# First-chunk pipeline re-ordered: skewed branches, per-unit LayerNorm, three-pass aggregation, later weight and residual loads

A Trainium2 kernel in raw Bass, reviewed for correctness before it was run.

## The reference

~~~python
import numpy as np
import jax
import jax.numpy as jnp
def _softmax(x, axis=-1):
    return jax.nn.softmax(x, axis=axis)
def _gelu(x):
    return jax.nn.gelu(x, approximate=True)
def _silu(x):
    return jax.nn.silu(x)
def _sigmoid(x):
    return jax.nn.sigmoid(x)
def _layernorm(x, axis=-1, eps=1e-05):
    m = jnp.mean(x, axis=axis, keepdims=True)
    v = jnp.var(x, axis=axis, keepdims=True)
    return (x - m) / jnp.sqrt(v + eps)
def _scatter_add(tgt, idx, src, axis=0):
    return tgt.at[idx].add(src)
def _segment_sum(src, seg, n):
    return jax.ops.segment_sum(src, seg, n)
kernel_name = 'mk_adj_preln_d1_adj_r2_e95156'
def setup_inputs(seed: int=0):
    np.random.seed(seed)
    _w = jnp.asarray
    def _rec_inputs():
        import jax
        import jax.numpy as jnp
        _gk = jax.random.key(seed)
        x = -0.0005207 + 1.001 * jax.random.normal(jax.random.fold_in(_gk, 1), (4096, 128), jnp.float32)
        _w = (1.0 + jnp.arange(4096, dtype=jnp.float32)) ** (-0.5)
        _w = _w / _w.mean()
        _pij = jnp.clip(0.000488281 * _w[:, None] * _w[None, :], 0.0, 1.0)
        _a = jax.random.uniform(jax.random.fold_in(_gk, 2), (4096, 4096)) < _pij
        _a = jnp.logical_or(_a, jnp.eye(4096, dtype=bool))
        _af = _a.astype(jnp.float32)
        _af = _af * jax.random.uniform(jax.random.fold_in(_gk, 3), (4096, 4096), jnp.float32, 0.05, 1)
        adj = _af
        return (x, adj)
    x, adj = _rec_inputs()
    def _L0_gnn_setup():
        import jax, jax.numpy as jnp
        import numpy as np
        N = 4096
        D = 128
        L = 3
        def _cxin_conv(x, a, eps, W, b):
            ax = a @ x
            h = ax + (1.0 + eps[0]) * ax
            for i in range(L):
                h = jax.nn.relu(h @ W[i].T + b[i])
            return h
        key = jax.random.key(seed)
        ks = jax.random.split(key, 8)
        s = 1.0 / np.sqrt(D)
        return {'x1': jax.random.normal(ks[0], (N, D), jnp.float32), 'x2': jax.random.normal(ks[1], (N, D), jnp.float32), 'G1': jax.random.uniform(ks[2], (N, N), jnp.float32), 'G2': jax.random.uniform(ks[3], (N, N), jnp.float32), 'eps1': jnp.zeros((1,), jnp.float32), 'eps2': jnp.zeros((1,), jnp.float32), 'W1': jax.random.normal(ks[4], (L, D, D), jnp.float32) * s, 'b1': jnp.zeros((L, D), jnp.float32), 'W2': jax.random.normal(ks[5], (L, D, D), jnp.float32) * s, 'b2': jnp.zeros((L, D), jnp.float32), 'Wm': jax.random.normal(ks[6], (D, 2 * D), jnp.float32) * (1.0 / np.sqrt(2 * D)), 'bm': jnp.zeros((D,), jnp.float32)}
    _L0_gnn_all = _L0_gnn_setup()
    _L0_gnn_in = {k: v for k, v in _L0_gnn_all.items() if k in ('x2', 'eps1', 'eps2', 'W1', 'b1', 'W2', 'b2', 'Wm', 'bm')}
    del _L0_gnn_all
    return {'x': x, 'adj': adj, 'L0_gnn_x2': _L0_gnn_in['x2'], 'L0_gnn_eps1': _L0_gnn_in['eps1'], 'L0_gnn_eps2': _L0_gnn_in['eps2'], 'L0_gnn_W1': _L0_gnn_in['W1'], 'L0_gnn_b1': _L0_gnn_in['b1'], 'L0_gnn_W2': _L0_gnn_in['W2'], 'L0_gnn_b2': _L0_gnn_in['b2'], 'L0_gnn_Wm': _L0_gnn_in['Wm'], 'L0_gnn_bm': _L0_gnn_in['bm']}
def reference(x, adj, L0_gnn_x2, L0_gnn_eps1, L0_gnn_eps2, L0_gnn_W1, L0_gnn_b1, L0_gnn_W2, L0_gnn_b2, L0_gnn_Wm, L0_gnn_bm):
    import jax
    import jax.numpy as jnp
    def _L0_gnn_ref(x1, x2, G1, G2, eps1, eps2, W1, b1, W2, b2, Wm, bm):
        import jax, jax.numpy as jnp
        import numpy as np
        N = 4096
        D = 128
        L = 3
        def _cxin_conv(x, a, eps, W, b):
            ax = a @ x
            h = ax + (1.0 + eps[0]) * ax
            for i in range(L):
                h = jax.nn.relu(h @ W[i].T + b[i])
            return h
        out1 = _cxin_conv(x1, G1, eps1, W1, b1)
        out2 = _cxin_conv(x2, G2, eps2, W2, b2)
        merged = jnp.concatenate((out1, out2), axis=1)
        return merged @ Wm.T + bm
    h = jnp.maximum(_layernorm(x, axis=-1), 0.0)
    x = x + _L0_gnn_ref(h, L0_gnn_x2, adj, adj, L0_gnn_eps1, L0_gnn_eps2, L0_gnn_W1, L0_gnn_b1, L0_gnn_W2, L0_gnn_b2, L0_gnn_Wm, L0_gnn_bm)
    return x
_drawn_inputs = setup_inputs
def setup_inputs(seed=0):
    import zlib
    import numpy as np
    out = dict(_drawn_inputs(seed))
    spreads = {'L0_gnn_b1': (0.0, 0.1), 'L0_gnn_b2': (0.0, 0.1), 'L0_gnn_bm': (0.0, 0.1)}
    factors = {}
    for name, (base, spread) in spreads.items():
        noise = np.random.default_rng([zlib.crc32(name.encode()), seed]).standard_normal(out[name].shape)
        drawn = base * np.exp(spread * noise) if base else spread * noise
        out[name] = jnp.asarray(drawn.astype(out[name].dtype))
    for name, factor in factors.items():
        out[name] = (out[name] * factor).astype(out[name].dtype)
    return out
~~~

## The kernel before

This version passed the check below.

~~~python
from contextlib import ExitStack
import concourse.bass as bass
from concourse import mybir
def gnn_layer_kernel(nc, adj_tiles, x_tiles, x2_tiles, x_t, w_t, bias_t, eps, out_t):
    F32 = mybir.dt.float32
    F32R = mybir.dt.float32r
    ALU = mybir.AluOpType
    ACT = mybir.ActivationFunctionType
    UNITS_ALL, P, UNIT_COLS = adj_tiles.shape
    D = x_t.shape[0]
    N = x_t.shape[1]
    CW = 512
    JB = UNIT_COLS // CW
    CHUNKS = N // CW
    U = UNITS_ALL // CHUNKS
    BLOCKS = N // P
    RING = 4
    LAYERS = 3
    STEPS = LAYERS + 1
    MATS = 2 * LAYERS + 2
    LN_EPS = 1e-5
    BRANCH_ORDER = (1, 0)
    FIRST_BRANCH = BRANCH_ORDER[0]
    assert U % RING == 0 and U == 8
    FINE = 2
    FINE_SIGNALS = JB - 1
    GROUPS = [(0,), (1,), (2, 3), (4, 5), (6, 7)]
    X_SLOTS = 4
    WARM_UP = 16
    LAYER_AFTER = {1: 0, 3: 1, 5: 2}
    MERGE_AFTER = 6
    OPERAND_AFTER = {1: 0, 3: 1, 5: 2, 7: 3}
    with ExitStack() as ctx:
        def sb(name, shape, dt=F32):
            return ctx.enter_context(nc.sbuf_tensor(name, shape, dt))
        def bank(name):
            return ctx.enter_context(nc.psum_tensor(name, [P, CW], F32))
        def sem(name):
            return ctx.enter_context(nc.semaphore(name))
        adj_raw = sb("adj_raw", [P, RING, UNIT_COLS])
        adj_hi = sb("adj_hi", [P, RING, UNIT_COLS], F32R)
        adj_lo = sb("adj_lo", [P, RING, UNIT_COLS], F32R)
        feat_hi = sb("feat_hi", [P, 2, BLOCKS, D], F32R)
        feat_lo = sb("feat_lo", [P, 2, BLOCKS, D], F32R)
        x_rows = sb("x_rows", [P, X_SLOTS, JB, D])
        x2_rows = sb("x2_rows", [P, 2, JB, D])
        stats = sb("stats", [P, 2 * JB, 6])
        mean_var = sb("mean_var", [P, 2 * JB, 2])
        var_eps = sb("var_eps", [P, 2 * JB])
        std = sb("std", [P, 2 * JB])
        rstd0 = sb("rstd0", [P, 2 * JB])
        newton = sb("newton", [P, 2 * JB])
        rstd = sb("rstd", [P, 2 * JB])
        w_raw = sb("w_raw", [P, MATS, D])
        w_hi = sb("w_hi", [P, MATS, D], F32R)
        w_lo = sb("w_lo", [P, MATS, D], F32R)
        bias = sb("bias", [P, MATS - 1])
        eps_sb = sb("eps_sb", [P, 2])
        ax_scale = sb("ax_scale", [P, 2])
        root_of_zero = sb("root_of_zero", [P, 1])
        zeros = sb("zeros", [P, CW], mybir.dt.bfloat16)
        act_f = sb("act_f", [P, 2, CW])
        act_hi = sb("act_hi", [P, 2, CW], F32R)
        act_lo = sb("act_lo", [P, 2, CW], F32R)
        x_res = sb("x_res", [P, CW])
        y_sb = sb("y_sb", [P, CW])
        acc = [bank(f"acc{b}") for b in range(2)]
        hidden = [bank(f"hidden{b}") for b in range(2)]
        merged = bank("merged")
        raw_loaded = [sem(f"raw_loaded{s}") for s in range(RING)]
        fine_loaded = [sem(f"fine_loaded{s}") for s in range(FINE * FINE_SIGNALS)]
        x_loaded = [sem(f"x_loaded{s}") for s in range(X_SLOTS)]
        x2_loaded = [sem(f"x2_loaded{s}") for s in range(2)]
        w_loaded = sem("w_loaded")
        bias_loaded = sem("bias_loaded")
        eps_loaded = sem("eps_loaded")
        res_loaded = sem("res_loaded")
        out_stored = sem("out_stored")
        hi_made = sem("hi_made")
        lo_made = sem("lo_made")
        fine_hi_made = sem("fine_hi_made")
        fine_lo_made = sem("fine_lo_made")
        zeros_made = sem("zeros_made")
        unit_used = sem("unit_used")
        stats_step = sem("stats_step")
        var_made = sem("var_made")
        std_made = sem("std_made")
        rstd_made = sem("rstd_made")
        norm_made = sem("norm_made")
        feat1_hi_made = sem("feat1_hi_made")
        relu_made = sem("relu_made")
        feat2_hi_made = sem("feat2_hi_made")
        feat1_lo_made = sem("feat1_lo_made")
        feat2_lo_made = sem("feat2_lo_made")
        w_hi_made = sem("w_hi_made")
        w_lo_made = sem("w_lo_made")
        scale_made = sem("scale_made")
        first_acc_done = sem("first_acc_done")
        hidden_done = [sem(f"hidden_done{b}") for b in range(2)]
        act_hi_made = [sem(f"act_hi_made{b}") for b in range(2)]
        act_f_made = [sem(f"act_f_made{b}") for b in range(2)]
        act_lo_made = [sem(f"act_lo_made{b}") for b in range(2)]
        merged_done = sem("merged_done")
        y_made = sem("y_made")
        def f32(ap):
            return ap.bitcast(F32)
        block = ctx.enter_context(nc.Block())
        @block.sync
        def _(sp):
            def load_unit(c, u):
                if not (isinstance(c, int) and c * U + u < RING):
                    sp.wait_ge(lo_made, c * U + (u + 1 - RING))
                sp.dma_start(adj_raw[:, u % RING, :], adj_tiles[c * U + u]).then_inc(raw_loaded[u % RING], 16)
            def load_x(u):
                if u >= X_SLOTS:
                    sp.wait_ge(feat1_lo_made, u + 1 - X_SLOTS)
                sp.dma_start(x_rows[:, u % X_SLOTS], x_tiles[u]).then_inc(x_loaded[u % X_SLOTS], 16)
            for group in GROUPS:
                for u in group:
                    load_x(u)
                for u in group:
                    if u >= 2:
                        sp.wait_ge(feat2_lo_made, u - 1)
                    sp.dma_start(x2_rows[:, u % 2], x2_tiles[u]).then_inc(x2_loaded[u % 2], 16)
                    if u < FINE:
                        for j in range(JB):
                            cols = slice(j * CW, (j + 1) * CW)
                            done = fine_loaded[u * FINE_SIGNALS + j] if j < FINE_SIGNALS else raw_loaded[u]
                            sp.dma_start(adj_raw[:, u, cols], adj_tiles[u][:, cols]).then_inc(done, 16)
                    else:
                        load_unit(0, u)
                    if u == 3:
                        sp.dma_start(w_raw[:, :, :], w_t).then_inc(w_loaded, 16)
                        sp.dma_start(bias[:, :], bias_t).then_inc(bias_loaded, 16)
                        sp.dma_start(eps_sb[:, :], eps.partition_broadcast(P)).then_inc(eps_loaded, 16)
            with sp.Fori(1, CHUNKS) as c:
                for u in range(U):
                    load_unit(c, u)
        @block.gpsimd
        def _(pool):
            pool.dma_start(x_res[:, :], x_t[:, 0:CW]).then_inc(res_loaded, 16)
            for u in range(U):
                rows = slice(u * JB, (u + 1) * JB)
                pool.wait_ge(x2_loaded[u % 2], 16 * (u // 2 + 1))
                pool.wait_ge(feat2_hi_made, u + 1)
                nc.gpsimd.tensor_tensor(feat_lo[:, 1, rows, :], x2_rows[:, u % 2], f32(feat_hi[:, 1, rows, :]),
                                        ALU.subtract).then_inc(feat2_lo_made, 1)
                pool.wait_ge(feat1_hi_made, u + 1)
                pool.wait_ge(relu_made, u + 1)
                nc.gpsimd.tensor_tensor(feat_lo[:, 0, rows, :], x_rows[:, u % X_SLOTS], f32(feat_hi[:, 0, rows, :]),
                                        ALU.subtract).then_inc(feat1_lo_made, 1)
            with pool.Fori(0, CHUNKS - 1) as c:
                pool.wait_ge(y_made, c + 1)
                pool.dma_start(out_t[:, bass.ds(c * CW, CW)], y_sb[:, :]).then_inc(out_stored, 16)
                pool.wait_ge(out_stored, 16 * (c + 1))
                pool.dma_start(x_res[:, :], x_t[:, bass.ds(c * CW + CW, CW)]).then_inc(res_loaded, 16)
            pool.wait_ge(y_made, CHUNKS)
            pool.dma_start(out_t[:, N - CW:N], y_sb[:, :]).then_inc(out_stored, 16)
            pool.wait_ge(out_stored, 16 * CHUNKS)
        @block.scalar
        def _(act):
            def high_of_unit(c, u):
                act.wait_ge(raw_loaded[u % RING], 16 * (c * (U // RING) + (u // RING + 1)))
                if not (isinstance(c, int) and c * U + u < RING):
                    act.wait_ge(unit_used, c * U + (u + 1 - RING))
                nc.scalar.activation(adj_hi[:, u % RING, :], adj_raw[:, u % RING, :], ACT.Copy).then_inc(hi_made, 1)
            def operand(m, k):
                for b in BRANCH_ORDER:
                    if k == 0:
                        if b == FIRST_BRANCH:
                            act.wait_ge(first_acc_done, m + 1)
                        else:
                            act.wait_ge(unit_used, m * U + U)
                        src, kw = acc[b], dict(func=ACT.Identity, scale=ax_scale[:, b:b + 1])
                    else:
                        act.wait_ge(hidden_done[b], m * LAYERS + k)
                        src, kw = hidden[b], dict(func=ACT.Relu, bias=bias[:, b * LAYERS + k - 1:b * LAYERS + k])
                    nc.scalar.activation(act_hi[:, b, :], src[:, :], **kw).then_inc(act_hi_made[b], 1)
                    nc.scalar.activation(act_f[:, b, :], src[:, :], **kw).then_inc(act_f_made[b], 1)
            def fine_high(u, j):
                cols = slice(j * CW, (j + 1) * CW)
                last = j == FINE_SIGNALS
                act.wait_ge(raw_loaded[u] if last else fine_loaded[u * FINE_SIGNALS + j], 16)
                nc.scalar.activation(adj_hi[:, u, cols], adj_raw[:, u, cols], ACT.Copy).then_inc(
                    hi_made if last else fine_hi_made, 1)
            def high_of_x2(u):
                act.wait_ge(x2_loaded[u % 2], 16 * (u // 2 + 1))
                nc.scalar.activation(feat_hi[:, 1, u * JB:(u + 1) * JB, :], x2_rows[:, u % 2],
                                     ACT.Copy).then_inc(feat2_hi_made, 1)
            def std_of_group(g):
                n = len(GROUPS[g]) * JB
                act.wait_ge(var_made, g + 1)
                nc.scalar.activation(std[:, 0:n], var_eps[:, 0:n], ACT.Sqrt).then_inc(std_made, 1)
            def rectify(u):
                act.wait_ge(norm_made, u + 1)
                xs = x_rows[:, u % X_SLOTS]
                nc.scalar.activation(feat_hi[:, 0, u * JB:(u + 1) * JB, :], xs, ACT.Relu).then_inc(feat1_hi_made, 1)
                nc.scalar.activation(xs, xs, ACT.Relu).then_inc(relu_made, 1)
            act.wait_ge(zeros_made, 1)
            nc.scalar.activation(root_of_zero[:, :], zeros[:, 0:1], ACT.Sqrt)
            for u in range(FINE):
                high_of_x2(u)
                std_of_group(u)
                for j in range(JB):
                    fine_high(u, j)
                    if j == JB // 2:
                        rectify(u)
            for u in range(FINE, U):
                g = [u in group for group in GROUPS].index(True)
                high_of_x2(u)
                if u == FINE:
                    std_of_group(g)
                high_of_unit(0, u)
                if u == GROUPS[g][-1] and g + 1 < len(GROUPS):
                    std_of_group(g + 1)
                rectify(u)
                if u == 5:
                    act.wait_ge(w_loaded, 16)
                    nc.scalar.activation(w_hi[:, :, :], w_raw[:, :, :], ACT.Copy).then_inc(w_hi_made, 1)
            act.wait_ge(bias_loaded, 16)
            act.wait_ge(scale_made, 1)
            with act.Fori(1, CHUNKS) as c:
                for u in range(U):
                    high_of_unit(c, u)
                    if u in OPERAND_AFTER:
                        operand(c - 1, OPERAND_AFTER[u])
            for k in range(STEPS):
                operand(CHUNKS - 1, k)
        @block.vector
        def _(dve):
            chain = [0]
            def step(ins):
                chain[0] += 1
                ins.then_inc(stats_step, 1)
                dve.wait_ge(stats_step, chain[0])
            def low_of_unit(c, u):
                dve.wait_ge(raw_loaded[u % RING], 16 * (c * (U // RING) + (u // RING + 1)))
                dve.wait_ge(hi_made, c * U + (u + 1))
                if not (isinstance(c, int) and c * U + u < RING):
                    dve.wait_ge(unit_used, c * U + (u + 1 - RING))
                nc.vector.tensor_tensor(adj_lo[:, u % RING, :], adj_raw[:, u % RING, :], f32(adj_hi[:, u % RING, :]),
                                        ALU.subtract).then_inc(lo_made, 1)
            def low_of_operand(m, k):
                for b in BRANCH_ORDER:
                    dve.wait_ge(act_hi_made[b], m * STEPS + (k + 1))
                    dve.wait_ge(act_f_made[b], m * STEPS + (k + 1))
                    nc.vector.tensor_tensor(act_lo[:, b, :], act_f[:, b, :], f32(act_hi[:, b, :]),
                                            ALU.subtract).then_inc(act_lo_made[b], 1)
            def result(m):
                dve.wait_ge(merged_done, m + 1)
                dve.wait_ge(res_loaded, 16 * (m + 1))
                nc.vector.scalar_tensor_tensor(y_sb[:, :], merged[:, :], bias[:, MATS - 2:MATS - 1], x_res[:, :],
                                               ALU.add, ALU.add).then_inc(y_made, 1)
            def variances(g):
                for i, u in enumerate(GROUPS[g]):
                    dve.wait_ge(x_loaded[u % X_SLOTS], 16 * (u // X_SLOTS + 1))
                    for j in range(JB):
                        last = nc.vector.bn_stats(stats[:, i * JB + j, :], x_rows[:, u % X_SLOTS, j, :])
                step(last)
                n = len(GROUPS[g]) * JB
                for j in range(n):
                    last = nc.vector.bn_aggr(mean_var[:, j, :], stats[:, j, :])
                step(last)
                nc.vector.tensor_scalar(var_eps[:, 0:n], mean_var[:, 0:n, 1], LN_EPS, None,
                                        ALU.add).then_inc(var_made, 1)
            def normalize(g):
                n = len(GROUPS[g]) * JB
                r0, nt, v = rstd0[:, 0:n], newton[:, 0:n], var_eps[:, 0:n]
                dve.wait_ge(std_made, g + 1)
                step(nc.vector.reciprocal(r0, std[:, 0:n]))
                step(nc.vector.tensor_tensor(nt, r0, r0, ALU.mult))
                step(nc.vector.scalar_tensor_tensor(nt, nt, -0.5, v, ALU.mult, ALU.mult))
                step(nc.vector.scalar_tensor_tensor(rstd[:, 0:n], nt, 1.5, r0, ALU.add, ALU.mult))
                for i, u in enumerate(GROUPS[g]):
                    for j in range(JB):
                        xs = x_rows[:, u % X_SLOTS, j, :]
                        k = i * JB + j
                        last = nc.vector.tensor_scalar(xs, xs, mean_var[:, k, 0:1], rstd[:, k:k + 1],
                                                       ALU.subtract, ALU.mult)
                    last.then_inc(norm_made, 1)
            def fine_low(u):
                for j in range(JB):
                    cols = slice(j * CW, (j + 1) * CW)
                    last = j == FINE_SIGNALS
                    if last:
                        dve.wait_ge(raw_loaded[u], 16)
                        dve.wait_ge(hi_made, u + 1)
                    else:
                        dve.wait_ge(fine_loaded[u * FINE_SIGNALS + j], 16)
                        dve.wait_ge(fine_hi_made, u * FINE_SIGNALS + j + 1)
                    nc.vector.tensor_tensor(adj_lo[:, u, cols], adj_raw[:, u, cols], f32(adj_hi[:, u, cols]),
                                            ALU.subtract).then_inc(lo_made if last else fine_lo_made, 1)
            nc.vector.memset(zeros[:, :], 0.0).then_inc(zeros_made, 1)
            for u in range(FINE):
                variances(u)
                normalize(u)
                fine_low(u)
            variances(FINE)
            normalize(FINE)
            for g in range(FINE, len(GROUPS)):
                first, second = GROUPS[g]
                low_of_unit(0, first)
                if g + 1 < len(GROUPS):
                    variances(g + 1)
                low_of_unit(0, second)
                if g + 1 < len(GROUPS):
                    normalize(g + 1)
            dve.wait_ge(eps_loaded, 16)
            dve.wait_ge(bias_loaded, 16)
            nc.vector.tensor_scalar(ax_scale[:, :], eps_sb[:, :], 1.0, 1.0, ALU.add, ALU.add).then_inc(scale_made, 1)
            dve.wait_ge(w_loaded, 16)
            dve.wait_ge(w_hi_made, 1)
            nc.vector.tensor_tensor(w_lo[:, :, :], w_raw[:, :, :], f32(w_hi[:, :, :]),
                                    ALU.subtract).then_inc(w_lo_made, 1)
            with dve.Fori(1, CHUNKS) as c:
                for u in range(U):
                    low_of_unit(c, u)
                    if u in OPERAND_AFTER:
                        low_of_operand(c - 1, OPERAND_AFTER[u])
                result(c - 1)
            for k in range(STEPS):
                low_of_operand(CHUNKS - 1, k)
            result(CHUNKS - 1)
        @block.tensor
        def _(pe):
            def product(out, lhs_hi, lhs_lo, rhs_hi, rhs_lo, start, stop, lo_ready=None):
                nc.tensor.matmul(out, lhs_lo, rhs_hi, start=start, stop=False)
                nc.tensor.matmul(out, lhs_hi, rhs_hi, start=False, stop=False)
                if lo_ready is not None:
                    pe.wait_ge(*lo_ready)
                return nc.tensor.matmul(out, lhs_hi, rhs_lo, start=False, stop=stop)
            def aggregate(c, u):
                s = u % RING
                fine = isinstance(c, int) and u < FINE
                if not fine:
                    pe.wait_ge(hi_made, c * U + (u + 1))
                for b in BRANCH_ORDER:
                    if isinstance(c, int):
                        pe.wait_ge(feat2_hi_made if b else feat1_hi_made, u + 1)
                        pe.wait_ge(feat2_lo_made if b else feat1_lo_made, u + 1)
                    elif u == 0:
                        pe.wait_ge(act_f_made[b], (c - 1) * STEPS + 1)
                    for j in range(JB):
                        blk = u * JB + j
                        cols = slice(j * CW, (j + 1) * CW)
                        lo_ready = None
                        if fine and b == FIRST_BRANCH:
                            if j < FINE_SIGNALS:
                                pe.wait_ge(fine_hi_made, u * FINE_SIGNALS + j + 1)
                                lo_ready = (fine_lo_made, u * FINE_SIGNALS + j + 1)
                            else:
                                pe.wait_ge(hi_made, u + 1)
                                lo_ready = (lo_made, u + 1)
                        elif j == 0:
                            lo_ready = (lo_made, c * U + (u + 1))
                        last = product(acc[b][:, :], feat_hi[:, b, blk, :], feat_lo[:, b, blk, :],
                                       adj_hi[:, s, cols], adj_lo[:, s, cols],
                                       start=(u == 0 and j == 0), stop=(u == U - 1 and j == JB - 1),
                                       lo_ready=lo_ready)
                    if u == U - 1 and b == FIRST_BRANCH:
                        last.then_inc(first_acc_done, 1)
                last.then_inc(unit_used, 1)
            def layer(m, l):
                for b in BRANCH_ORDER:
                    w = b * LAYERS + l
                    pe.wait_ge(act_hi_made[b], m * STEPS + (l + 1))
                    pe.wait_ge(act_f_made[b], m * STEPS + (l + 1))
                    product(hidden[b][:, :], w_hi[:, w, :], w_lo[:, w, :], act_hi[:, b, :], act_lo[:, b, :],
                            start=True, stop=True,
                            lo_ready=(act_lo_made[b], m * STEPS + (l + 1))).then_inc(hidden_done[b], 1)
            def merge(m):
                for b in BRANCH_ORDER:
                    w = 2 * LAYERS + b
                    pe.wait_ge(act_hi_made[b], m * STEPS + STEPS)
                    last = product(merged[:, :], w_hi[:, w, :], w_lo[:, w, :], act_hi[:, b, :], act_lo[:, b, :],
                                   start=(b == BRANCH_ORDER[0]), stop=(b == BRANCH_ORDER[1]), lo_ready=(act_lo_made[b], m * STEPS + STEPS))
                last.then_inc(merged_done, 1)
            pe.wait_ge(zeros_made, 1)
            for _ in range(WARM_UP):
                nc.tensor.matmul(merged[:, :], zeros[:, 0:P], zeros[:, :], start=True, stop=True)
            for u in range(U):
                aggregate(0, u)
            pe.wait_ge(w_hi_made, 1)
            pe.wait_ge(w_lo_made, 1)
            with pe.Fori(1, CHUNKS) as c:
                for u in range(U):
                    aggregate(c, u)
                    if u in LAYER_AFTER:
                        layer(c - 1, LAYER_AFTER[u])
                    if u == MERGE_AFTER:
                        merge(c - 1)
            for l in range(LAYERS):
                layer(CHUNKS - 1, l)
            merge(CHUNKS - 1)
def kernel(x, adj, L0_gnn_x2, L0_gnn_eps1, L0_gnn_eps2, L0_gnn_W1, L0_gnn_b1, L0_gnn_W2, L0_gnn_b2, L0_gnn_Wm,
           L0_gnn_bm):
    import numpy as np
    import concourse.bacc as bacc
    from concourse import mybir
    from concourse.bass_utils import run_bass_kernel_spmd
    P, CW, JB = 128, 512, 4
    x, adj, x2 = np.asarray(x), np.asarray(adj), np.asarray(L0_gnn_x2)
    n, d = x.shape
    units = n // (P * JB)
    def rows(a):
        return np.ascontiguousarray(a.reshape(units, JB, P, d).transpose(0, 2, 1, 3))
    adj_tiles = adj.reshape(n // CW, CW, units, JB, P).transpose(0, 2, 4, 3, 1)
    ins = {
        "adj_tiles": adj_tiles.reshape(n // CW * units, P, JB * CW),
        "x_tiles": rows(x),
        "x2_tiles": rows(x2),
        "x_t": x.T,
        "w_t": np.concatenate([np.asarray(L0_gnn_W1).transpose(2, 0, 1), np.asarray(L0_gnn_W2).transpose(2, 0, 1),
                               np.asarray(L0_gnn_Wm).reshape(d, 2, d).transpose(2, 1, 0)], axis=1),
        "bias_t": np.concatenate([np.asarray(L0_gnn_b1), np.asarray(L0_gnn_b2),
                                  np.asarray(L0_gnn_bm).reshape(1, d)]).T,
        "eps": np.concatenate([np.asarray(L0_gnn_eps1), np.asarray(L0_gnn_eps2)]),
    }
    ins = {k: np.ascontiguousarray(v) for k, v in ins.items()}
    nc = bacc.Bacc("TRN2", target_bir_lowering=False, num_devices=1)
    aps = {k: nc.dram_tensor(k, v.shape, mybir.dt.from_np(v.dtype), kind="ExternalInput").ap() for k, v in ins.items()}
    out_t = nc.dram_tensor("out_t", (d, n), mybir.dt.float32, kind="ExternalOutput").ap()
    gnn_layer_kernel(nc, out_t=out_t, **aps)
    r = run_bass_kernel_spmd(nc, [ins], core_ids=[0])
    return r.results[0]["out_t"].T
~~~

## The change

The change shortens the start of the kernel by bringing the second branch's operands and the adjacency in ahead of `x`, and by running the LayerNorm branch one unit behind the branch that needs no normalisation. Statistics are handled per unit instead of in groups, three units are now split in fine column pieces, and the weight and residual loads move later. Each unit's aggregation runs as three passes (high·high, low·high, high·low), so TensorE can start before the low parts exist.

~~~diff
--- before.py
+++ after.py
@@ -21,13 +21,12 @@
     LN_EPS = 1e-5
     BRANCH_ORDER = (1, 0)
     FIRST_BRANCH = BRANCH_ORDER[0]
     assert U % RING == 0 and U == 8
-    FINE = 2
+    FINE = 3
     FINE_SIGNALS = JB - 1
-    GROUPS = [(0,), (1,), (2, 3), (4, 5), (6, 7)]
     X_SLOTS = 4
-    WARM_UP = 16
+    WARM_UP = 8
     LAYER_AFTER = {1: 0, 3: 1, 5: 2}
     MERGE_AFTER = 6
     OPERAND_AFTER = {1: 0, 3: 1, 5: 2, 7: 3}
     with ExitStack() as ctx:
@@ -43,15 +42,15 @@
         feat_hi = sb("feat_hi", [P, 2, BLOCKS, D], F32R)
         feat_lo = sb("feat_lo", [P, 2, BLOCKS, D], F32R)
         x_rows = sb("x_rows", [P, X_SLOTS, JB, D])
         x2_rows = sb("x2_rows", [P, 2, JB, D])
-        stats = sb("stats", [P, 2 * JB, 6])
-        mean_var = sb("mean_var", [P, 2 * JB, 2])
-        var_eps = sb("var_eps", [P, 2 * JB])
-        std = sb("std", [P, 2 * JB])
-        rstd0 = sb("rstd0", [P, 2 * JB])
-        newton = sb("newton", [P, 2 * JB])
-        rstd = sb("rstd", [P, 2 * JB])
+        stats = sb("stats", [P, JB, 6])
+        mean_var = sb("mean_var", [P, JB, 2])
+        var_eps = sb("var_eps", [P, JB])
+        std = sb("std", [P, JB])
+        rstd0 = sb("rstd0", [P, JB])
+        newton = sb("newton", [P, JB])
+        rstd = sb("rstd", [P, JB])
         w_raw = sb("w_raw", [P, MATS, D])
         w_hi = sb("w_hi", [P, MATS, D], F32R)
         w_lo = sb("w_lo", [P, MATS, D], F32R)
         bias = sb("bias", [P, MATS - 1])
@@ -114,32 +113,29 @@
             def load_x(u):
                 if u >= X_SLOTS:
                     sp.wait_ge(feat1_lo_made, u + 1 - X_SLOTS)
                 sp.dma_start(x_rows[:, u % X_SLOTS], x_tiles[u]).then_inc(x_loaded[u % X_SLOTS], 16)
-            for group in GROUPS:
-                for u in group:
-                    load_x(u)
-                for u in group:
-                    if u >= 2:
-                        sp.wait_ge(feat2_lo_made, u - 1)
-                    sp.dma_start(x2_rows[:, u % 2], x2_tiles[u]).then_inc(x2_loaded[u % 2], 16)
-                    if u < FINE:
-                        for j in range(JB):
-                            cols = slice(j * CW, (j + 1) * CW)
-                            done = fine_loaded[u * FINE_SIGNALS + j] if j < FINE_SIGNALS else raw_loaded[u]
-                            sp.dma_start(adj_raw[:, u, cols], adj_tiles[u][:, cols]).then_inc(done, 16)
-                    else:
-                        load_unit(0, u)
-                    if u == 3:
-                        sp.dma_start(w_raw[:, :, :], w_t).then_inc(w_loaded, 16)
-                        sp.dma_start(bias[:, :], bias_t).then_inc(bias_loaded, 16)
-                        sp.dma_start(eps_sb[:, :], eps.partition_broadcast(P)).then_inc(eps_loaded, 16)
+            for u in range(U):
+                if u >= 2:
+                    sp.wait_ge(feat2_lo_made, u - 1)
+                sp.dma_start(x2_rows[:, u % 2], x2_tiles[u]).then_inc(x2_loaded[u % 2], 16)
+                if u < FINE:
+                    for j in range(JB):
+                        cols = slice(j * CW, (j + 1) * CW)
+                        done = fine_loaded[u * FINE_SIGNALS + j] if j < FINE_SIGNALS else raw_loaded[u]
+                        sp.dma_start(adj_raw[:, u, cols], adj_tiles[u][:, cols]).then_inc(done, 16)
+                else:
+                    load_unit(0, u)
+                load_x(u)
+                if u == U - 2:
+                    sp.dma_start(w_raw[:, :, :], w_t).then_inc(w_loaded, 16)
+                    sp.dma_start(bias[:, :], bias_t).then_inc(bias_loaded, 16)
+                    sp.dma_start(eps_sb[:, :], eps.partition_broadcast(P)).then_inc(eps_loaded, 16)
             with sp.Fori(1, CHUNKS) as c:
                 for u in range(U):
                     load_unit(c, u)
         @block.gpsimd
         def _(pool):
-            pool.dma_start(x_res[:, :], x_t[:, 0:CW]).then_inc(res_loaded, 16)
             for u in range(U):
                 rows = slice(u * JB, (u + 1) * JB)
                 pool.wait_ge(x2_loaded[u % 2], 16 * (u // 2 + 1))
                 pool.wait_ge(feat2_hi_made, u + 1)
@@ -148,8 +144,9 @@
                 pool.wait_ge(feat1_hi_made, u + 1)
                 pool.wait_ge(relu_made, u + 1)
                 nc.gpsimd.tensor_tensor(feat_lo[:, 0, rows, :], x_rows[:, u % X_SLOTS], f32(feat_hi[:, 0, rows, :]),
                                         ALU.subtract).then_inc(feat1_lo_made, 1)
+            pool.dma_start(x_res[:, :], x_t[:, 0:CW]).then_inc(res_loaded, 16)
             with pool.Fori(0, CHUNKS - 1) as c:
                 pool.wait_ge(y_made, c + 1)
                 pool.dma_start(out_t[:, bass.ds(c * CW, CW)], y_sb[:, :]).then_inc(out_stored, 16)
                 pool.wait_ge(out_stored, 16 * (c + 1))
@@ -186,38 +183,35 @@
             def high_of_x2(u):
                 act.wait_ge(x2_loaded[u % 2], 16 * (u // 2 + 1))
                 nc.scalar.activation(feat_hi[:, 1, u * JB:(u + 1) * JB, :], x2_rows[:, u % 2],
                                      ACT.Copy).then_inc(feat2_hi_made, 1)
-            def std_of_group(g):
-                n = len(GROUPS[g]) * JB
-                act.wait_ge(var_made, g + 1)
-                nc.scalar.activation(std[:, 0:n], var_eps[:, 0:n], ACT.Sqrt).then_inc(std_made, 1)
+            def std_of_x(u):
+                act.wait_ge(var_made, u + 1)
+                nc.scalar.activation(std[:, :], var_eps[:, :], ACT.Sqrt).then_inc(std_made, 1)
             def rectify(u):
                 act.wait_ge(norm_made, u + 1)
                 xs = x_rows[:, u % X_SLOTS]
                 nc.scalar.activation(feat_hi[:, 0, u * JB:(u + 1) * JB, :], xs, ACT.Relu).then_inc(feat1_hi_made, 1)
                 nc.scalar.activation(xs, xs, ACT.Relu).then_inc(relu_made, 1)
             act.wait_ge(zeros_made, 1)
             nc.scalar.activation(root_of_zero[:, :], zeros[:, 0:1], ACT.Sqrt)
-            for u in range(FINE):
+            for u in range(U):
                 high_of_x2(u)
-                std_of_group(u)
-                for j in range(JB):
-                    fine_high(u, j)
-                    if j == JB // 2:
-                        rectify(u)
-            for u in range(FINE, U):
-                g = [u in group for group in GROUPS].index(True)
-                high_of_x2(u)
-                if u == FINE:
-                    std_of_group(g)
-                high_of_unit(0, u)
-                if u == GROUPS[g][-1] and g + 1 < len(GROUPS):
-                    std_of_group(g + 1)
-                rectify(u)
-                if u == 5:
-                    act.wait_ge(w_loaded, 16)
-                    nc.scalar.activation(w_hi[:, :, :], w_raw[:, :, :], ACT.Copy).then_inc(w_hi_made, 1)
+                if u < FINE:
+                    for j in range(JB):
+                        fine_high(u, j)
+                        if u >= 1 and j == 0:
+                            std_of_x(u - 1)
+                        if u >= 1 and j == 2:
+                            rectify(u - 1)
+                else:
+                    std_of_x(u - 1)
+                    high_of_unit(0, u)
+                    rectify(u - 1)
+            std_of_x(U - 1)
+            rectify(U - 1)
+            act.wait_ge(w_loaded, 16)
+            nc.scalar.activation(w_hi[:, :, :], w_raw[:, :, :], ACT.Copy).then_inc(w_hi_made, 1)
             act.wait_ge(bias_loaded, 16)
             act.wait_ge(scale_made, 1)
             with act.Fori(1, CHUNKS) as c:
                 for u in range(U):
@@ -250,35 +244,29 @@
                 dve.wait_ge(merged_done, m + 1)
                 dve.wait_ge(res_loaded, 16 * (m + 1))
                 nc.vector.scalar_tensor_tensor(y_sb[:, :], merged[:, :], bias[:, MATS - 2:MATS - 1], x_res[:, :],
                                                ALU.add, ALU.add).then_inc(y_made, 1)
-            def variances(g):
-                for i, u in enumerate(GROUPS[g]):
-                    dve.wait_ge(x_loaded[u % X_SLOTS], 16 * (u // X_SLOTS + 1))
-                    for j in range(JB):
-                        last = nc.vector.bn_stats(stats[:, i * JB + j, :], x_rows[:, u % X_SLOTS, j, :])
+            def variances(u):
+                dve.wait_ge(x_loaded[u % X_SLOTS], 16 * (u // X_SLOTS + 1))
+                for j in range(JB):
+                    last = nc.vector.bn_stats(stats[:, j, :], x_rows[:, u % X_SLOTS, j, :])
                 step(last)
-                n = len(GROUPS[g]) * JB
-                for j in range(n):
+                for j in range(JB):
                     last = nc.vector.bn_aggr(mean_var[:, j, :], stats[:, j, :])
                 step(last)
-                nc.vector.tensor_scalar(var_eps[:, 0:n], mean_var[:, 0:n, 1], LN_EPS, None,
-                                        ALU.add).then_inc(var_made, 1)
-            def normalize(g):
-                n = len(GROUPS[g]) * JB
-                r0, nt, v = rstd0[:, 0:n], newton[:, 0:n], var_eps[:, 0:n]
-                dve.wait_ge(std_made, g + 1)
-                step(nc.vector.reciprocal(r0, std[:, 0:n]))
+                nc.vector.tensor_scalar(var_eps[:, :], mean_var[:, :, 1], LN_EPS, None, ALU.add).then_inc(var_made, 1)
+            def normalize(u):
+                r0, nt = rstd0[:, :], newton[:, :]
+                dve.wait_ge(std_made, u + 1)
+                step(nc.vector.reciprocal(r0, std[:, :]))
                 step(nc.vector.tensor_tensor(nt, r0, r0, ALU.mult))
-                step(nc.vector.scalar_tensor_tensor(nt, nt, -0.5, v, ALU.mult, ALU.mult))
-                step(nc.vector.scalar_tensor_tensor(rstd[:, 0:n], nt, 1.5, r0, ALU.add, ALU.mult))
-                for i, u in enumerate(GROUPS[g]):
-                    for j in range(JB):
-                        xs = x_rows[:, u % X_SLOTS, j, :]
-                        k = i * JB + j
-                        last = nc.vector.tensor_scalar(xs, xs, mean_var[:, k, 0:1], rstd[:, k:k + 1],
-                                                       ALU.subtract, ALU.mult)
-                    last.then_inc(norm_made, 1)
+                step(nc.vector.scalar_tensor_tensor(nt, nt, -0.5, var_eps[:, :], ALU.mult, ALU.mult))
+                step(nc.vector.scalar_tensor_tensor(rstd[:, :], nt, 1.5, r0, ALU.add, ALU.mult))
+                for j in range(JB):
+                    xs = x_rows[:, u % X_SLOTS, j, :]
+                    last = nc.vector.tensor_scalar(xs, xs, mean_var[:, j, 0:1], rstd[:, j:j + 1],
+                                                   ALU.subtract, ALU.mult)
+                last.then_inc(norm_made, 1)
             def fine_low(u):
                 for j in range(JB):
                     cols = slice(j * CW, (j + 1) * CW)
                     last = j == FINE_SIGNALS
@@ -290,22 +278,15 @@
                         dve.wait_ge(fine_hi_made, u * FINE_SIGNALS + j + 1)
                     nc.vector.tensor_tensor(adj_lo[:, u, cols], adj_raw[:, u, cols], f32(adj_hi[:, u, cols]),
                                             ALU.subtract).then_inc(lo_made if last else fine_lo_made, 1)
             nc.vector.memset(zeros[:, :], 0.0).then_inc(zeros_made, 1)
-            for u in range(FINE):
+            for u in range(U):
+                if u < FINE:
+                    fine_low(u)
+                else:
+                    low_of_unit(0, u)
                 variances(u)
                 normalize(u)
-                fine_low(u)
-            variances(FINE)
-            normalize(FINE)
-            for g in range(FINE, len(GROUPS)):
-                first, second = GROUPS[g]
-                low_of_unit(0, first)
-                if g + 1 < len(GROUPS):
-                    variances(g + 1)
-                low_of_unit(0, second)
-                if g + 1 < len(GROUPS):
-                    normalize(g + 1)
             dve.wait_ge(eps_loaded, 16)
             dve.wait_ge(bias_loaded, 16)
             nc.vector.tensor_scalar(ax_scale[:, :], eps_sb[:, :], 1.0, 1.0, ALU.add, ALU.add).then_inc(scale_made, 1)
             dve.wait_ge(w_loaded, 16)
@@ -322,45 +303,49 @@
                 low_of_operand(CHUNKS - 1, k)
             result(CHUNKS - 1)
         @block.tensor
         def _(pe):
-            def product(out, lhs_hi, lhs_lo, rhs_hi, rhs_lo, start, stop, lo_ready=None):
-                nc.tensor.matmul(out, lhs_lo, rhs_hi, start=start, stop=False)
-                nc.tensor.matmul(out, lhs_hi, rhs_hi, start=False, stop=False)
-                if lo_ready is not None:
-                    pe.wait_ge(*lo_ready)
+            def product(out, lhs_hi, lhs_lo, rhs_hi, rhs_lo, start, stop, lo_ready):
+                nc.tensor.matmul(out, lhs_hi, rhs_hi, start=start, stop=False)
+                nc.tensor.matmul(out, lhs_lo, rhs_hi, start=False, stop=False)
+                pe.wait_ge(*lo_ready)
                 return nc.tensor.matmul(out, lhs_hi, rhs_lo, start=False, stop=stop)
-            def aggregate(c, u):
+            def aggregate(c, u, b):
                 s = u % RING
-                fine = isinstance(c, int) and u < FINE
+                first_chunk = isinstance(c, int)
+                fine = first_chunk and u < FINE and b == FIRST_BRANCH
+                if first_chunk:
+                    pe.wait_ge(feat2_hi_made if b else feat1_hi_made, u + 1)
+                elif u == 0:
+                    pe.wait_ge(act_f_made[b], (c - 1) * STEPS + 1)
                 if not fine:
                     pe.wait_ge(hi_made, c * U + (u + 1))
-                for b in BRANCH_ORDER:
-                    if isinstance(c, int):
-                        pe.wait_ge(feat2_hi_made if b else feat1_hi_made, u + 1)
-                        pe.wait_ge(feat2_lo_made if b else feat1_lo_made, u + 1)
-                    elif u == 0:
-                        pe.wait_ge(act_f_made[b], (c - 1) * STEPS + 1)
-                    for j in range(JB):
-                        blk = u * JB + j
-                        cols = slice(j * CW, (j + 1) * CW)
-                        lo_ready = None
-                        if fine and b == FIRST_BRANCH:
-                            if j < FINE_SIGNALS:
-                                pe.wait_ge(fine_hi_made, u * FINE_SIGNALS + j + 1)
-                                lo_ready = (fine_lo_made, u * FINE_SIGNALS + j + 1)
-                            else:
-                                pe.wait_ge(hi_made, u + 1)
-                                lo_ready = (lo_made, u + 1)
-                        elif j == 0:
-                            lo_ready = (lo_made, c * U + (u + 1))
-                        last = product(acc[b][:, :], feat_hi[:, b, blk, :], feat_lo[:, b, blk, :],
-                                       adj_hi[:, s, cols], adj_lo[:, s, cols],
-                                       start=(u == 0 and j == 0), stop=(u == U - 1 and j == JB - 1),
-                                       lo_ready=lo_ready)
-                    if u == U - 1 and b == FIRST_BRANCH:
-                        last.then_inc(first_acc_done, 1)
-                last.then_inc(unit_used, 1)
+                for j in range(JB):
+                    if fine and j < FINE_SIGNALS:
+                        pe.wait_ge(fine_hi_made, u * FINE_SIGNALS + j + 1)
+                    elif fine:
+                        pe.wait_ge(hi_made, u + 1)
+                    nc.tensor.matmul(acc[b][:, :], feat_hi[:, b, u * JB + j, :], adj_hi[:, s, j * CW:(j + 1) * CW],
+                                     start=(u == 0 and j == 0), stop=False)
+                if first_chunk:
+                    pe.wait_ge(feat2_lo_made if b else feat1_lo_made, u + 1)
+                for j in range(JB):
+                    nc.tensor.matmul(acc[b][:, :], feat_lo[:, b, u * JB + j, :], adj_hi[:, s, j * CW:(j + 1) * CW],
+                                     start=False, stop=False)
+                if not fine:
+                    pe.wait_ge(lo_made, c * U + (u + 1))
+                for j in range(JB):
+                    if fine and j < FINE_SIGNALS:
+                        pe.wait_ge(fine_lo_made, u * FINE_SIGNALS + j + 1)
+                    elif fine:
+                        pe.wait_ge(lo_made, u + 1)
+                    last = nc.tensor.matmul(acc[b][:, :], feat_hi[:, b, u * JB + j, :],
+                                            adj_lo[:, s, j * CW:(j + 1) * CW],
+                                            start=False, stop=(u == U - 1 and j == JB - 1))
+                if b != FIRST_BRANCH:
+                    last.then_inc(unit_used, 1)
+                elif u == U - 1:
+                    last.then_inc(first_acc_done, 1)
             def layer(m, l):
                 for b in BRANCH_ORDER:
                     w = b * LAYERS + l
                     pe.wait_ge(act_hi_made[b], m * STEPS + (l + 1))
@@ -378,14 +363,18 @@
             pe.wait_ge(zeros_made, 1)
             for _ in range(WARM_UP):
                 nc.tensor.matmul(merged[:, :], zeros[:, 0:P], zeros[:, :], start=True, stop=True)
             for u in range(U):
-                aggregate(0, u)
+                aggregate(0, u, BRANCH_ORDER[0])
+                if u >= 1:
+                    aggregate(0, u - 1, BRANCH_ORDER[1])
+            aggregate(0, U - 1, BRANCH_ORDER[1])
             pe.wait_ge(w_hi_made, 1)
             pe.wait_ge(w_lo_made, 1)
             with pe.Fori(1, CHUNKS) as c:
                 for u in range(U):
-                    aggregate(c, u)
+                    for b in BRANCH_ORDER:
+                        aggregate(c, u, b)
                     if u in LAYER_AFTER:
                         layer(c - 1, LAYER_AFTER[u])
                     if u == MERGE_AFTER:
                         merge(c - 1)
~~~

## The check

The check is the build for the chip, then a run in the instruction-level simulator with its race detector on. The run must end, and the outputs must be finite and agree with the reference within bounds. The ways it can end:

A. it passes
B. a data race: two accesses to the same memory (SBUF, PSUM or DRAM) that nothing orders, a PSUM bank conflict among them
C. a semaphore race: a wait that different increments can meet, or an increment or clear that is not ordered with a wait and can change what the wait sees
D. deadlock or hang: instructions wait on each other for ever, whether the build finds the cycle, the simulator stops, or the run times out
E. NaN or inf turns up in an output or on the way
F. wrong values: finite, but they differ from the reference by more than the check allows
G. a read of memory that was never written or still holds another tile's data, or an access out of bounds
H. the build refuses the kernel: no space, an operand or instruction that the hardware rules do not allow, or a check of the builder such as low-precision accumulation
I. the chip stops the program with an error

## The review, before the run

**Ring slots of `adj_raw`, `adj_hi`, `adj_lo`.** In chunk 0 TensorE runs branch 1 of unit u, then branch 0 of unit u-1. `unit_used` rises only under `if b != FIRST_BRANCH`, on the last matmul of branch 0, which is the later reader of that unit. ScalarE's `high_of_unit(0, 4)` waits for `unit_used` >= 1, so `aggregate(0, 0, 1)` and `aggregate(0, 0, 0)` have both finished with slot 0. Branch 0 waited on `lo_made`, so VectorE's read of `adj_hi` is covered too. The refill of `adj_raw` waits on `lo_made` >= 1, and the subtract behind that count waited for the high copy. Chunk 0 ends with `unit_used` = 8, which chunk 1's `c * U + (u + 1 - RING)` = 5, 6, … expects.

**Fine pieces.** `FINE = 3` is below `RING = 4`. `fine_loaded` grows to 9, and `fine_hi_made` and `fine_lo_made` each reach 9 from a single engine in order. Branch 1 waits `u * FINE_SIGNALS + j + 1` for each piece and `hi_made`/`lo_made` for the fourth. Branch 0 is not `fine`; it waits for the whole unit with `hi_made` and `lo_made` >= u+1.

**Deadlock in the skew.** This place deserves the least trust.
- VectorE `normalize(u)` waits for `std_made` u+1, which ScalarE gives in iteration u+1, after `high_of_x2(u+1)`.
- That load waits for `feat2_lo_made` >= u, the pool's unit u-1. Before it, the pool needs `feat1_lo` of unit u-2, hence `rectify(u-2)`, issued in ScalarE iteration u-1. The chain steps back.
- In ScalarE iteration 4, `high_of_unit(0, 4)` needs `aggregate(0, 0, 0)`, behind `aggregate(0, 1, 1)`. These need only `rectify(0)` and the low parts of units 0 and 1.
- In iteration 7 it needs `unit_used` >= 4, that is `aggregate(0, 3, 0)` behind `aggregate(0, 4, 1)`. These need `rectify(3)` (iteration 4) and `lo_made` 5, which VectorE produces before `normalize(4)`.
- SP's waits at u=7 are `feat2_lo_made` >= 6, `lo_made` >= 4 and `feat1_lo_made` >= 4, all already reachable.
- The last unit is closed by `std_of_x(U - 1)` and `rectify(U - 1)`. Each index 0..7 occurs once.

**Statistics buffers, now [P, JB].**
- `stats` and `mean_var` are rewritten after a `step` wait that follows their last reader.
- `var_eps` for u+1 follows `std_made` for u and the Newton steps.
- ScalarE rewrites `std` only after `var_made` u+2, which follows the stepped reciprocal that read it.
- The order from `normalize(u-1)` through the low subtract to `variances(u)` was already there for the fine units.

**`x_rows`, `x2_rows`.** The refill of `x_rows` waits on `feat1_lo_made`, behind `feat1_hi_made` and `relu_made`. The refill of `x2_rows` waits on `feat2_lo_made`, behind `feat2_hi_made`. Load counts `16 * (u // X_SLOTS + 1)` and `16 * (u // 2 + 1)` match the number of DMAs per semaphore.

**PSUM.** `acc[1]` and `acc[0]` are separate 2 KiB banks, so both accumulation groups may be open, as the Trainium skill's "PSUM — Partial Sum Buffer" page permits. `start` falls on the first high·high matmul, which covers all 512 columns; `stop` falls on the last high·low one. `first_acc_done` follows unit 7 of branch 1, and chunk 1 waits on `act_f_made[b]` before restarting a bank. `merge(m)` still follows `result(m-1)` through the earlier `act_lo_made` wait in `layer(m, 2)`.

**Weights, bias, eps, residual.** They load at u=6; ScalarE waits on `w_loaded`, and TensorE waits on both `w_hi_made` and `w_lo_made`. VectorE posts `scale_made` before waiting on `w_hi_made`, so there is no cycle. `x_res` for chunk 0 loads after the pool loop, still one DMA per `res_loaded` step of 16.

**Build and numerics.** No use of `GROUPS` remains, and `product` always receives `lo_ready`. SBUF stays near 201 KiB per partition, under the usable 208, and shrinks slightly. The same three products are summed in another order, so the rounding change is negligible. Eight warm-up matmuls write only `merged`, which restarts with `start`.

Chances: A 93%, B 2%, C 1%, D 2%, E 0.3%, F 0.7%, G 0.4%, H 0.5%, I 0.1%.
Forecast: A

## The result

The version passed the check.

## Why

**Release of a ring slot.** Branch 0 reads each unit last, in chunk 0 now one unit behind branch 1. The release stands under `if b != FIRST_BRANCH:` as `last.then_inc(unit_used, 1)`, on branch 0's final matmul. ScalarE and VectorE wait on `unit_used` before they rewrite `adj_hi` and `adj_lo`. The count is still one per unit, so chunk 0 ends at 8. An increment under branch 1 would have kept the count right but freed the slot while branch 0 still had to read it: a race (not run).

**The skew against the ring.** TensorE issues `aggregate(0, u, BRANCH_ORDER[0])`, then `aggregate(0, u - 1, BRANCH_ORDER[1])`. Unit 4 is the first to reuse a slot, and ScalarE's copy of it waits for `unit_used` >= 1, the end of branch 0 of unit 0. That work sits behind branch 1 of unit 1, whose `hi_made` count is 2, so TensorE needs nothing from unit 4. With a lag of four units it would sit behind branch 1 of unit 4, which needs `hi_made` 5. ScalarE would wait for TensorE and TensorE for ScalarE (not run).

**ScalarE and VectorE in the LayerNorm loop.**
- In VectorE's order, `normalize(u-1)` stands before the low part of unit u, and waits for `std_made` >= u.
- In ScalarE's order for u >= `FINE`, `std_of_x(u - 1)` comes right after `high_of_x2(u)`, then `high_of_unit(0, u)`, then `rectify(u - 1)`.
- So the deviation is out before ScalarE can block on a ring slot or on `norm_made` in that trip.
- In fine units 1 and 2, `std_of_x(u - 1)` follows piece 0 and `rectify(u - 1)` follows piece 2.
- With `rectify` in front of `std_of_x`, ScalarE would wait for `norm_made` and VectorE for `std_made`, for ever (not run).
- The last unit has no following trip; `std_of_x(U - 1)` and `rectify(U - 1)` after the loop close it.

**SP's single queue.** At u = 7 it waits for `feat2_lo_made` 6, `lo_made` 4 and `feat1_lo_made` 4. The first stands, in the pool's order, behind `rectify(4)` in ScalarE's trip u = 5; the last needs `rectify(3)`, in trip u = 4. SP issued the loads of both trips earlier.

**Smaller statistics tiles.** `stats`, `mean_var`, `std` and the rest now hold one unit. VectorE runs `variances(u)` and then `normalize(u)`, so unit u+1 starts only after `normalize(u)` has been issued. The `step` waits and the `std_made` wait cover the chain. ScalarE rewrites `std` only after the next `var_made`, which comes later than the stepped `reciprocal` that read it.

**Three-pass accumulation.** `start` is on the first high·high matmul (`u == 0 and j == 0`) and `stop` on the last high·low one. Both branches' groups are open together, but `acc[0]` and `acc[1]` are each 512 fp32 columns, one bank, and the earlier version also interleaved them. Leaving `start` on the low·high pass would have cleared the written-bits after the high·high pass, and that same matmul would have overwritten the sum (not run).

**Fine piece counts.** Three units times `FINE_SIGNALS` = 3 gives 9 increments each on `fine_hi_made` and `fine_lo_made`. The largest wait is 2·3 + 2 + 1 = 9.

**Not settled.** The pass shows that the run ended, without a reported race and within bounds. It does not show the margin on the bounds, nor which of these orderings is tight. No timing is shown, so whether the start became shorter is open.

## On a chip

The pass leaves open the accuracy of ScalarE's `Sqrt` on silicon, which the Trainium skill's "ScalarE: Activation LUTs" page calls loosely budgeted; in the code one Newton step on `rstd0` follows it. It also leaves open whether `WARM_UP = 8` matmuls still fill the time before the first real ones: "TensorE: Matmul & The Clock Gate" ties the clock release to about 3.4 µs of sustained work, and no chip run is shown.

## The review in hindsight

The forecast was right. Two steps decided it: placing the `unit_used` increment on the later reader of each slot ("rises only under `if b != FIRST_BRANCH`"), and tracing the skew with counts at u = 4 and u = 7 instead of accepting that a one-unit lag is harmless.

One link was left implicit. For u = 7 the review says of `lo_made` 5 that "VectorE produces before `normalize(4)`". That shows what the low part does not wait for, but not that VectorE can get there. In VectorE's order the low part of unit 4 sits behind `normalize(3)`, which needs `std_made` 4. The review's first bullet supplies it: ScalarE gives `std_made` u+1 in iteration u+1, here iteration 4, three trips before the wait at u = 7. The conclusion stands; the two facts were not joined.

## What to carry to other kernels

When two consumers of one ring slot run in order on one engine and are skewed against each other, put the release on the one that now reads last, and check that the lag leaves a slot to spare: list what the releasing work stands behind in its own engine's order. When a step is delayed by one trip, write out each engine's order for the first reused slot and for the last trip, and find the line after the loop that closes the final index. When accumulation passes are reordered, follow `start` to the first matmul that is actually issued in the bank; a later one clears the written-bits and loses the partial sum.
